# A change to a kernel

A Trainium2 kernel in Tile for eight cores. Each change is traced through the code before it is run; then its result is given, and at the end why.

## The reference

~~~python
import numpy as np
import jax
import jax.numpy as jnp
def _softmax(x, axis=-1):
    return jax.nn.softmax(x, axis=axis)
def _gelu(x):
    return jax.nn.gelu(x, approximate=True)
def _silu(x):
    return jax.nn.silu(x)
def _sigmoid(x):
    return jax.nn.sigmoid(x)
def _layernorm(x, axis=-1, eps=1e-05):
    m = jnp.mean(x, axis=axis, keepdims=True)
    v = jnp.var(x, axis=axis, keepdims=True)
    return (x - m) / jnp.sqrt(v + eps)
def _scatter_add(tgt, idx, src, axis=0):
    return tgt.at[idx].add(src)
def _segment_sum(src, seg, n):
    return jax.ops.segment_sum(src, seg, n)
kernel_name = 'mk_adj_preln_d4_adj_r2_e48ccd'
def setup_float32(seed: int=0):
    np.random.seed(seed)
    _w = jnp.asarray
    def _rec_inputs():
        import jax
        import jax.numpy as jnp
        _gk = jax.random.key(0)
        x = -0.0005207 + 1.001 * jax.random.normal(jax.random.fold_in(_gk, 1), (4096, 128), jnp.float32)
        _a = jax.random.bernoulli(jax.random.fold_in(_gk, 2), 0.000976562, (4096, 4096))
        _a = jnp.logical_or(_a, jnp.swapaxes(_a, -1, -2))
        _a = jnp.logical_or(_a, jnp.eye(4096, dtype=bool))
        _af = _a.astype(jnp.float32)
        _af = _af * jax.random.uniform(jax.random.fold_in(_gk, 3), (4096, 4096), jnp.float32, 0.05, 1)
        adj = _af
        return (x, adj)
    x, adj = _rec_inputs()
    def _L0_gnn_setup():
        import jax, jax.numpy as jnp
        import numpy as np
        N = 8192
        IN_DIM = 128
        OUT_DIM = 128
        def _message(X, A, W):
            deg = jnp.sum(A, axis=1, keepdims=True)
            A_norm = A / jnp.where(deg > 0, deg, 1.0)
            return A_norm @ X @ W
        key = jax.random.key(0)
        k1, k2, k3, k4 = jax.random.split(key, 4)
        X = jax.random.normal(k1, (N, IN_DIM), dtype=jnp.float32)
        A = jax.random.uniform(k2, (N, N), dtype=jnp.float32)
        W_in = jax.random.normal(k3, (IN_DIM, OUT_DIM), dtype=jnp.float32) / np.sqrt(IN_DIM)
        W_out = jax.random.normal(k4, (IN_DIM, OUT_DIM), dtype=jnp.float32) / np.sqrt(IN_DIM)
        return {'X': X, 'A': A, 'W_in': W_in, 'W_out': W_out}
    _L0_gnn_all = _L0_gnn_setup()
    _L0_gnn_in = {k: v for k, v in _L0_gnn_all.items() if k in ('W_in', 'W_out')}
    del _L0_gnn_all
    def _L1_gnn_setup():
        import jax, jax.numpy as jnp
        import numpy as np
        N, E, D = (4096, 4096, 128)
        key = jax.random.key(0)
        k1, k2 = jax.random.split(key)
        X = jax.random.normal(k1, (N, D), dtype=jnp.float32)
        H = jax.random.uniform(k2, (N, E), dtype=jnp.float32)
        return {'X': X, 'H': H}
    _L1_gnn_all = _L1_gnn_setup()
    _L1_gnn_in = {k: v for k, v in _L1_gnn_all.items() if k in ()}
    del _L1_gnn_all
    def _L2_gnn_setup():
        import jax, jax.numpy as jnp
        import numpy as np
        N = 8192
        F_IN = 128
        F_OUT = 128
        key = jax.random.key(0)
        k1, k2, k3 = jax.random.split(key, 3)
        x = jax.random.normal(k1, (N, F_IN), dtype=jnp.float32)
        adj = jax.random.uniform(k2, (N, N), dtype=jnp.float32)
        stdv = 1.0 / np.sqrt(F_OUT)
        w = jax.random.uniform(k3, (2 * F_IN, F_OUT), dtype=jnp.float32, minval=-stdv, maxval=stdv)
        return {'input': x, 'adj': adj, 'weight': w}
    _L2_gnn_all = _L2_gnn_setup()
    _L2_gnn_in = {k: v for k, v in _L2_gnn_all.items() if k in ('weight',)}
    del _L2_gnn_all
    def _L3_gnn_setup():
        import jax, jax.numpy as jnp
        import numpy as np
        N = 8192
        U = 128
        AVG_DEGREE = 32
        key = jax.random.key(0)
        kx, ka, kw = jax.random.split(key, 3)
        x = jax.random.normal(kx, (N, U), dtype=jnp.float32)
        adj = (jax.random.uniform(ka, (N, N)) < AVG_DEGREE / N).astype(jnp.float32)
        W = jax.random.normal(kw, (U, U), dtype=jnp.float32) * 0.05
        b = jnp.zeros((U,), dtype=jnp.float32)
        return {'x': x, 'adj': adj, 'W': W, 'b': b}
    _L3_gnn_all = _L3_gnn_setup()
    _L3_gnn_in = {k: v for k, v in _L3_gnn_all.items() if k in ('W', 'b')}
    del _L3_gnn_all
    return {'x': x, 'adj': adj, 'L0_gnn_W_in': _L0_gnn_in['W_in'], 'L0_gnn_W_out': _L0_gnn_in['W_out'], 'L2_gnn_weight': _L2_gnn_in['weight'], 'L3_gnn_W': _L3_gnn_in['W'], 'L3_gnn_b': _L3_gnn_in['b']}
def reference_float32(x, adj, L0_gnn_W_in, L0_gnn_W_out, L2_gnn_weight, L3_gnn_W, L3_gnn_b):
    import jax
    import jax.numpy as jnp
    def _L0_gnn_ref(X, A, W_in, W_out):
        import jax, jax.numpy as jnp
        import numpy as np
        N = 8192
        IN_DIM = 128
        OUT_DIM = 128
        def _message(X, A, W):
            deg = jnp.sum(A, axis=1, keepdims=True)
            A_norm = A / jnp.where(deg > 0, deg, 1.0)
            return A_norm @ X @ W
        X_in = _message(X, A, W_in)
        X_out = _message(X, A.T, W_out)
        return X_in + X_out
    def _L1_gnn_ref(X, H):
        import jax, jax.numpy as jnp
        import numpy as np
        N, E, D = (4096, 4096, 128)
        msg = jnp.matmul(H.T, X)
        inv_deg = 1.0 / H.sum(axis=0)
        inv_deg = jnp.where(jnp.isinf(inv_deg), 0.0, inv_deg)
        return msg * inv_deg[:, None]
    def _L2_gnn_ref(input, adj, weight):
        import jax, jax.numpy as jnp
        import numpy as np
        N = 8192
        F_IN = 128
        F_OUT = 128
        support = adj @ input
        h = jnp.concatenate([input, support], axis=1)
        return h @ weight
    def _L3_gnn_ref(x, adj, W, b):
        import jax, jax.numpy as jnp
        import numpy as np
        N = 8192
        U = 128
        AVG_DEGREE = 32
        adj = jax.lax.stop_gradient(adj)
        neigh1 = adj @ x
        x1 = jax.nn.swish(neigh1 @ W + b)
        neigh2 = adj @ x1
        x2 = jax.nn.swish(neigh2 @ W + b)
        return x2
    h = jnp.maximum(_layernorm(x, axis=-1), 0.0)
    x = x + _L0_gnn_ref(h, adj, L0_gnn_W_in, L0_gnn_W_out)
    h = jnp.maximum(_layernorm(x, axis=-1), 0.0)
    x = x + _L1_gnn_ref(h, adj)
    h = jnp.maximum(_layernorm(x, axis=-1), 0.0)
    x = x + _L2_gnn_ref(h, adj, L2_gnn_weight)
    h = jnp.maximum(_layernorm(x, axis=-1), 0.0)
    x = x + _L3_gnn_ref(h, adj, L3_gnn_W, L3_gnn_b)
    return x
_drawn_inputs = setup_float32
def setup_float32(seed=0):
    import zlib
    import numpy as np
    out = dict(_drawn_inputs(seed))
    spreads = {'L3_gnn_b': (0.0, 0.1)}
    factors = {}
    for name, (base, spread) in spreads.items():
        noise = np.random.default_rng([zlib.crc32(name.encode()), seed]).standard_normal(out[name].shape)
        drawn = base * np.exp(spread * noise) if base else spread * noise
        out[name] = jnp.asarray(drawn.astype(out[name].dtype))
    for name, factor in factors.items():
        out[name] = (out[name] * factor).astype(out[name].dtype)
    return out
def setup_inputs():
    return {k: jnp.asarray(v).astype(jnp.bfloat16) for k, v in setup_float32(0).items()}
def reference(**inputs):
    out = reference_float32(**{k: v.astype(jnp.float32) for k, v in inputs.items()})
    return jax.tree.map(lambda v: v.astype(jnp.bfloat16), out)
~~~

## The kernel

This version passes the check below.

~~~python
from concourse import mybir
from concourse.masks import make_identity
BF = mybir.dt.bfloat16
F32 = mybir.dt.float32
ALU = mybir.AluOpType
ACT = mybir.ActivationFunctionType
CORES = ("core_a", "core_b", "hbm")
G = [list(range(8))]
EPS = 1e-5
def input_shard_spec():
    return {"x": (CORES, None), "adj": (CORES, None)}
def kernel(tc, ins, outs):
    nc = tc.nc
    x, adj, out = ins["x"], ins["adj"], outs[0]
    from contextlib import ExitStack
    with ExitStack() as ctx:
        sb = ctx.enter_context(tc.sbuf_pool(name="sb", bufs=1))
        wk = ctx.enter_context(tc.sbuf_pool(name="wk", bufs=3))
        ps = ctx.enter_context(tc.psum_pool(name="ps", bufs=1))
        A0 = [sb.tile([128, 512], BF, name=f"A0_{b}") for b in range(4)]
        A = [None] + [sb.tile([128, 4, 512], BF, name=f"A{s}") for s in range(1, 8)]
        AT = [sb.tile([128, 2, 512], BF, name=f"AT{j}") for j in range(14)]
        S7 = sb.tile([128, 16, 128], BF, name="S7")
        AT7 = sb.tile([128, 2, 512, 2], BF, name="BT")
        xs = sb.tile([128, 4, 128], BF, name="xs")
        wio = sb.tile([128, 256], BF, name="wio")
        wa = sb.tile([128, 128], BF, name="wa")
        wb = sb.tile([128, 128], BF, name="wb")
        w3 = sb.tile([128, 128], BF, name="w3")
        b3 = sb.tile([128, 128], BF, name="b3")
        bb = sb.tile([128, 128], BF, name="bb")
        ones = sb.tile([128, 128], BF, name="ones")
        ftp = [sb.tile([128, 2, 128], BF, name=f"ftp{h}") for h in range(2)]
        ident = sb.tile([128, 128], BF, name="ident")
        ctx.enter_context(tc.manual_schedule(engines={mybir.EngineType.PE, mybir.EngineType.DVE, mybir.EngineType.Activation, mybir.EngineType.SP, mybir.EngineType.Pool}))
        nc.scalar.preload_act_table(ACT.Sqrt)
        make_identity(nc, ident[:])
        nc.sync.dma_start(out=xs[:], in_=x.rearrange("(p b) f -> p b f", b=4))
        av = adj.rearrange("(p b) j -> p b j", b=4)
        for b in range(4):
            nc.sync.dma_start(out=A0[b][:], in_=av[:, b, 0:512])
            if b == 1:
                nc.sync.dma_start(out=wio[:, 0:128], in_=ins["L0_gnn_W_in"][:, :])
                nc.sync.dma_start(out=wio[:, 128:256], in_=ins["L0_gnn_W_out"][:, :])
        for s in range(1, 8):
            nc.sync.dma_start(out=A[s][:], in_=av[:, :, s * 512:(s + 1) * 512])
        nc.sync.dma_start(out=S7[:], in_=adj.rearrange("(a g) (s k r) -> s k a g r", g=16, s=8, k=4)[7])
        nc.gpsimd.memset(b3[:], 0.0)
        nc.gpsimd.memset(ones[:], 1.0)
        for h in range(2):
            nc.gpsimd.memset(ftp[h][:], 0.0)
        warm = sb.tile([128, 512], BF, name="warm")
        nc.vector.memset(warm[:], 0.0)
        def bank(tag, bufs, shape=(128, 512), dt=F32):
            return ps.tile(list(shape), dt, name=tag, tag=tag, bufs=bufs)
        def keep_warm(n, cols=512):
            dump = bank("misc", 2)
            for _ in range(n):
                nc.tensor.matmul(dump[:, 0:cols], warm[:, 0:128], warm[:, 0:cols], start=True, stop=True)
        keep_warm(5)
        gall = sb.tile([128, 8, 516], BF, name="gall")
        rs0 = [sb.tile([128, 8, 258], BF, name=f"rs0_{h}") for h in range(2)]
        rs1 = [sb.tile([128, 8, 128], BF, name=f"rs1_{c}") for c in range(4)]
        h2a = [sb.tile([128, 8, 128], BF, name=f"h2a_{c}") for c in range(4)]
        h3a = [sb.tile([128, 8, 128], BF, name=f"h3a_{c}") for c in range(4)]
        x1a = [sb.tile([128, 8, 128], BF, name=f"x1a_{c}") for c in range(4)]
        fin = [sb.tile([128, 8, 256], BF, name=f"fin_{c}") for c in range(5)]
        bufs = [gall, *rs0, *rs1, *h2a, *h3a, *x1a, *fin]
        nsem = len(bufs)
        gi = sb.tile([128, 4, 129], BF, name="gi")
        go = sb.tile([128, 4, 129], BF, name="go")
        snd0 = [sb.tile([128, 8, 2, 129], BF, name=f"snd0_{h}") for h in range(2)]
        snd1 = [sb.tile([128, 8, 128], BF, name=f"snd1_{c}") for c in range(4)]
        h1 = [sb.tile([128, 128], BF, name=f"h1_{b}") for b in range(4)]
        h2 = [sb.tile([128, 128], BF, name=f"h2_{c}") for c in range(4)]
        h2T = [sb.tile([128, 128], BF, name=f"h2T_{c}") for c in range(4)]
        h3 = [sb.tile([128, 128], BF, name=f"h3_{c}") for c in range(4)]
        x1s = [sb.tile([128, 128], BF, name=f"x1s_{c}") for c in range(4)]
        xo = [sb.tile([128, 2, 128], BF, name=f"xo_{c}") for c in range(5)]
        xp = [sb.tile([128, 128], F32, name=f"xp_{b}") for b in range(4)]
        x1 = [sb.tile([128, 128], F32, name=f"x1_{b}") for b in range(4)]
        x2 = [sb.tile([128, 128], F32, name=f"x2_{b}") for b in range(4)]
        x3p = [sb.tile([128, 2, 128], F32, name=f"x3_{h}") for h in range(2)]
        x3 = [x3p[b // 2][:, b % 2, :] for b in range(4)]
        eps = sb.tile([128, 1], F32, name="eps")
        nc.vector.memset(eps[:], EPS)
        def layernorm_relu(dst, src):
            st = wk.tile([128, 6], F32, name="st", bufs=4)
            mv = wk.tile([128, 2], F32, name="mv", bufs=4)
            rstd = wk.tile([128, 1], F32, name="rstd", bufs=4)
            r = wk.tile([128, 128], F32, name="r", bufs=4)
            def variance():
                nc.vector.bn_aggr(mv[:], st[:])
                nc.scalar.activation(rstd[:], mv[:, 1:2], ACT.Sqrt, bias=eps[:])
            return [lambda: nc.vector.bn_stats(st[:], src),
                    variance,
                    lambda: nc.vector.tensor_scalar(r[:], src, mv[:, 0:1], 0.0, ALU.subtract, ALU.max),
                    lambda: nc.vector.reciprocal(rstd[:], rstd[:]),
                    lambda: nc.vector.tensor_scalar(dst, r[:], rstd[:], None, ALU.mult)]
        def weave(first, second=(), lag=0):
            first, second = list(first), list(second)
            for i in range(max(len(first), lag + len(second))):
                if i < len(first):
                    first[i]()
                if 0 <= i - lag < len(second):
                    second[i - lag]()
        h0 = sb.tile([128, 4, 128], BF, name="h0")
        h0T = sb.tile([128, 4, 128], BF, name="h0T")
        nc.vector.memset(gi[:, :, 128:129], 1.0)
        nc.vector.memset(go[:, :, 128:129], 1.0)
        st0 = wk.tile([128, 4, 6], F32, name="st0", bufs=1)
        mv0 = wk.tile([128, 4, 2], F32, name="mv0", bufs=1)
        rs = wk.tile([128, 4], F32, name="rs", bufs=1)
        nm = wk.tile([128, 2], F32, name="nm", bufs=1)
        r0 = wk.tile([128, 2, 128], F32, name="r0", bufs=1)
        for b in range(4):
            nc.vector.bn_stats(st0[:, b, :], xs[:, b, :])
        for b in range(4):
            nc.vector.bn_aggr(mv0[:, b, :], st0[:, b, :])
        nc.scalar.activation(rs[:], mv0[:, :, 1:2].rearrange("p b o -> p (b o)"), ACT.Sqrt, bias=eps[:])
        for b in range(2):
            nc.vector.tensor_scalar(r0[:, b, :], xs[:, b, :], mv0[:, b, 0:1], 0.0, ALU.subtract, ALU.max)
        nc.vector.reciprocal(rs[:], rs[:])
        nc.vector.scalar_tensor_tensor(nm[:], mv0[:, 2:4, 0:1].rearrange("p b o -> p (b o)"), -1.0, rs[:, 2:4], ALU.mult, ALU.mult)
        for b in range(2):
            nc.vector.tensor_scalar(h0[:, b, :], r0[:, b, :], rs[:, b:b + 1], None, ALU.mult)
        for b in range(2, 4):
            nc.scalar.activation(h0[:, b, :], xs[:, b, :], ACT.Relu, bias=nm[:, b - 2:b - 1], scale=rs[:, b:b + 1])
        def tile_of(s, bq, b):
            return A[s][:, b, bq:512:4] if s else A0[b][:, bq:512:4]
        def project(h):
            pt = bank("misc", 2, (128, 256), BF)
            for k in range(2):
                nc.tensor.transpose(pt[:, k * 128:(k + 1) * 128], h0[:, 2 * h + k, :], ident[:])
            nc.vector.tensor_copy(h0T[:, 2 * h:2 * h + 2, :], pt[:].rearrange("p (b f) -> p b f", b=2))
        def project2(h):
            pg = bank("med", 2)
            for k in range(2):
                nc.tensor.matmul(pg[:, k * 256:(k + 1) * 256], h0T[:, 2 * h + k, :], wio[:], start=True, stop=True)
            v = pg[:].rearrange("p (k w f) -> p k w f", k=2, w=2)
            nc.vector.tensor_copy(go[:, 2 * h:2 * h + 2, 0:128], v[:, :, 1, :])
            nc.scalar.copy(gi[:, 2 * h:2 * h + 2, 0:128], v[:, :, 0, :])
        with tc.collective(replica_groups=G, shared_outs=[t[:] for t in bufs], sems=nsem) as cc:
            sem = dict(zip([id(t) for t in bufs], cc.sems))
            def bcast(dst, src, part=slice(0, 128), **how):
                inc = cc.remote_dma_broadcast_einops(dst[part, :, :], src, remote_sem=sem[id(dst)], **how)
                cc.wait_inc(sem[id(dst)], inc, acquire=[dst[:]])
            AG = dict(repeat="R p f -> S p R f")
            A2A = dict(rearrange="R p S f -> S p R f")
            def partials(s, hb):
                pc = bank("med", 2, (128, 2, 129))
                for bb in range(2):
                    for b in range(4):
                        nc.tensor.matmul(pc[:, bb, :], tile_of(s, 2 * hb + bb, b), go[:, b, :], start=b == 0, stop=b == 3)
                if s == 7 and hb == 1:
                    nc.scalar.copy(snd0[hb][:, s, :, :], pc[:])
                else:
                    nc.vector.tensor_copy(snd0[hb][:, s, :, :], pc[:])
            def transposes(s, hb, eng):
                tp = bank("big", 4, (128, 2, 512), BF)
                for bb in range(2):
                    for b in range(4):
                        nc.tensor.transpose(tp[:, bb, b * 128:(b + 1) * 128], tile_of(s, 2 * hb + bb, b), ident[:])
                if eng == "v":
                    nc.vector.tensor_copy(AT[2 * s + hb][:], tp[:])
                else:
                    nc.scalar.copy(AT[2 * s + hb][:], tp[:])
            tp0 = [bank("big", 4, (128, 2, 512), BF) for _ in range(2)]
            for b in range(4):
                for bq in range(4):
                    nc.tensor.transpose(tp0[bq // 2][:, bq % 2, b * 128:(b + 1) * 128], tile_of(0, bq, b), ident[:])
            project(0)
            project(1)
            project2(0)
            project2(1)
            for hb in range(2):
                nc.scalar.copy(AT[hb][:], tp0[hb][:])
            transposes(1, 0, "s")
            transposes(1, 1, "s")
            bcast(gall, gi[:].rearrange("p b f -> p (b f)"), **AG)
            for s in range(8):
                if s > 5:
                    transposes(2, s - 6, "s")
                for hb in range(2):
                    partials(s, hb)
            for hb in range(2):
                bcast(rs0[hb], snd0[hb][:].rearrange("p s b f -> p s (b f)"), **A2A)
            def at(j):
                return AT[j // 2][:, j % 2, :] if j < 28 else AT7[:, j // 2 - 14, :, j % 2]
            def transposes7(h):
                i = S7[:].rearrange("p g r -> p (g r)").bitcast(F32).rearrange("p (g c h) -> p h g c", g=16, h=2)[:, h]
                o = AT7[:, h].rearrange("p n w -> p (n w)").bitcast(F32).rearrange("p (b a k) -> p k b a", b=4, k=4)
                nc.vector.transpose(o, i)
            rsum = sb.tile([128, 4, 129], F32, name="rsum")
            d0 = sb.tile([128, 4], F32, name="d0")
            inv0 = sb.tile([128, 4], F32, name="inv0")
            inv1 = sb.tile([128, 4], F32, name="inv1")
            z = sb.tile([128, 4], F32, name="z")
            def l0_sum(h):
                t4 = wk.tile([128, 4, 258], BF, name="t4", bufs=2)
                t2 = wk.tile([128, 2, 258], BF, name="t2", bufs=2)
                return [lambda: nc.vector.tensor_add(t4[:], rs0[h][:, 0:4, :], rs0[h][:, 4:8, :]),
                        lambda: nc.vector.tensor_add(t2[:], t4[:, 0:2, :], t4[:, 2:4, :]),
                        lambda: nc.vector.tensor_add(rsum[:, 2 * h:2 * h + 2, :].rearrange("p b f -> p (b f)"), t2[:, 0, :], t2[:, 1, :])]
            def l1_degrees():
                degc = rsum[:, :, 128:129].rearrange("p b o -> p (b o)")
                nc.gpsimd.tensor_scalar(z[:], degc, 0.0, None, ALU.is_equal)
                nc.gpsimd.tensor_add(inv1[:], degc, z[:])
                nc.vector.reciprocal(inv1[:], inv1[:])
                nc.gpsimd.tensor_scalar(z[:], z[:], -1.0, 1.0, ALU.mult, ALU.add)
                nc.gpsimd.tensor_mul(inv1[:], inv1[:], z[:])
            for i in range(8):
                transposes(3 + i // 2, i % 2, "s" if i % 2 else "v")
                if i in (2, 4):
                    transposes7(i // 2 - 1)
            nc.scalar.dma_start(out=wa[:], in_=ins["L2_gnn_weight"][0:128, :])
            nc.scalar.dma_start(out=wb[:], in_=ins["L2_gnn_weight"][128:256, :])
            nc.scalar.dma_start(out=w3[:], in_=ins["L3_gnn_W"][:, :])
            nc.scalar.dma_start(out=b3[0:1, :], in_=ins["L3_gnn_b"][None, :])
            nc.scalar.dma_start(out=bb[:], in_=ins["L3_gnn_b"][None, :].to_broadcast([128, 128]))
            def l0_degrees(h):
                degc = rsum[:, 2 * h:2 * h + 2, 128:129].rearrange("p b o -> p (b o)")
                return [lambda: nc.vector.scalar_tensor_tensor(d0[:, 2 * h:2 * h + 2], degc, 0.0, degc, ALU.is_le, ALU.max),
                        lambda: nc.vector.reciprocal(inv0[:, 2 * h:2 * h + 2], d0[:, 2 * h:2 * h + 2])]
            def l0_x(b):
                nc.gpsimd.tensor_scalar(xp[b][:], rsum[:, b, 0:128], inv0[:, b:b + 1], None, ALU.mult)
                nc.gpsimd.tensor_add(xp[b][:], xp[b][:], xs[:, b, :])
            acc = []
            rd = [wk.tile([128, 1], F32, name="rd", bufs=4) for _ in range(4)]
            rd1 = [wk.tile([128, 1], F32, name="rd1", bufs=4) for _ in range(4)]
            for b in range(4):
                acc.append(bank("big", 4, (128, 129)) if b < 2 else bank("med", 2, (128, 129)))
                for j in range(32):
                    nc.tensor.matmul(acc[b][:], at(j)[:, b * 128:(b + 1) * 128], gall[:, j // 4, (j % 4) * 129:(j % 4 + 1) * 129],
                                     start=j == 0, stop=j == 31)
            def row_degree(b):
                deg = acc[b][:, 128:129]
                return [lambda: nc.vector.tensor_scalar(rd1[b][:], deg, 0.0, None, ALU.is_le),
                        lambda: nc.vector.scalar_tensor_tensor(rd[b][:], deg, 1.0, rd1[b][:], ALU.mult, ALU.max),
                        lambda: nc.vector.reciprocal(rd[b][:], rd[b][:])]
            def l0_chain(b):
                return [lambda: nc.vector.scalar_tensor_tensor(x1[b][:], acc[b][:, 0:128], rd[b][:], xp[b][:], ALU.mult, ALU.add),
                        *layernorm_relu(h1[b][:], x1[b][:])]
            x0 = [lambda: nc.vector.scalar_tensor_tensor(xp[0][:], rsum[:, 0, 0:128], inv0[:, 0:1], xs[:, 0, :], ALU.mult, ALU.add)]
            steps = {**{f"p{h}": l0_sum(h) for h in range(2)}, **{f"g{h}": l0_degrees(h) for h in range(2)}, "x0": x0,
                     **{f"r{b}": row_degree(b) for b in range(4)}, **{f"c{b}": l0_chain(b) for b in range(4)},
                     "x1": [lambda: l0_x(1)], "x2": [lambda: l0_x(2), lambda: l0_x(3)]}
            for k in ("p0 p0 p0 p1 g0 r0 g0 x1 r0 p1 r0 x0 p1 c0 g1 r1 c0 g1 x2 x2 r1 c0 r1 c0 c1 c0 c1 c0 c1 r2 c1 r2 c1 r2 c1 "
                      "c2 c2 c2 r3 c2 r3 c2 r3 c2 c3 c3 c3 c3 c3 c3").split():
                steps[k].pop(0)()
            l1_degrees()
            def l1_mm(pbs, c, b):
                for s in range(8):
                    nc.tensor.matmul(pbs[s // 4][:, s % 4 * 128:(s % 4 + 1) * 128], tile_of(s, c, b), h1[b][:],
                                     start=b == 0 and s % 4 == 0, stop=b == 3, skip_group_check=True)
            def l1_send(pbs, c):
                for hs in range(2):
                    dst = snd1[c][:, hs * 4:hs * 4 + 4, :]
                    src = pbs[hs][:].rearrange("p (s f) -> p s f", s=4)
                    if hs == 0 and c != 2:
                        nc.vector.tensor_copy(dst, src)
                    else:
                        nc.scalar.copy(dst, src)
                bcast(rs1[c], snd1[c][:], **A2A)
            def l1_sum(c):
                sm = bank("misc", 2, (128, 128))
                for r in range(8):
                    nc.tensor.matmul(sm[:], ident[:], rs1[c][:, r, :], start=r == 0, stop=r == 7)
                return [lambda: nc.vector.scalar_tensor_tensor(x2[c][:], sm[:], inv1[:, c:c + 1], x1[c][:], ALU.mult, ALU.add),
                        *layernorm_relu(h2[c][:], x2[c][:]),
                        lambda: bcast(h2a[c], h2[c][:], **AG)]
            def l1_sum_vector(c):
                u4 = wk.tile([128, 4, 128], BF, name="u4", bufs=1)
                u2 = wk.tile([128, 2, 128], BF, name="u2", bufs=1)
                u1 = wk.tile([128, 128], F32, name="u1", bufs=1)
                return [lambda: nc.vector.tensor_add(u4[:], rs1[c][:, 0:4, :], rs1[c][:, 4:8, :]),
                        lambda: nc.vector.tensor_add(u2[:], u4[:, 0:2, :], u4[:, 2:4, :]),
                        lambda: nc.vector.tensor_add(u1[:], u2[:, 0, :], u2[:, 1, :]),
                        lambda: nc.vector.scalar_tensor_tensor(x2[c][:], u1[:], inv1[:, c:c + 1], x1[c][:], ALU.mult, ALU.add),
                        *layernorm_relu(h2[c][:], x2[c][:]),
                        lambda: bcast(h2a[c], h2[c][:], **AG)]
            def l2_own(c):
                tr = bank("med", 2, (128, 128), BF)
                nc.tensor.transpose(tr[:], h2[c][:], ident[:])
                nc.scalar.copy(h2T[c][:], tr[:])
            ROWS = [(128, slice(0, 128), slice(b, b + 1)) for b in range(4)]
            class Pass:
                def __init__(self, src, pieces, evac):
                    self.pieces = pieces
                    self.F = [bank("big", 4, (128, bs.stop - bs.start, w)) for w, _, bs in pieces]
                    self.done = [0] * len(pieces)
                    self.src = src
                    self.evac = evac
                    self.ft = [None] * len(pieces)
                def run(self, i, *cs, part=range(8)):
                    w, rows, bs = self.pieces[i]
                    for c in cs:
                        for r in part:
                            j = 4 * r + c
                            rhs = at(j).rearrange("q (b p) -> q b p", b=4)[:, bs, rows]
                            nc.tensor.matmul(self.F[i][:], self.src[c][:, r, :], rhs,
                                             start=self.done[i] == 0, stop=self.done[i] == 31)
                            self.done[i] += 1
                    if self.done[i] == 32 and w < 128:
                        self.ft[i] = ftp[bs.start // 2]
                        nc.vector.tensor_copy(self.ft[i][:, :, rows], self.F[i][:])
                    elif self.done[i] == 32:
                        self.ft[i] = wk.tile([128, bs.stop - bs.start, w], BF, name=f"ft{w}_{bs.stop - bs.start}", bufs=4)
                        if self.evac == "s":
                            nc.scalar.copy(self.ft[i][:], self.F[i][:])
                        elif self.evac == "g":
                            nc.gpsimd.tensor_copy(self.ft[i][:], self.F[i][:])
                        else:
                            nc.vector.tensor_copy(self.ft[i][:], self.F[i][:])
            pbs = {c: [bank("big", 4) for _ in range(2)] for c in range(2)}
            for b in range(3):
                for c in range(2):
                    l1_mm(pbs[c], c, b)
            for c in range(2):
                l1_mm(pbs[c], c, 3)
                l1_send(pbs[c], c)
            pb2 = [bank("big", 4) for _ in range(2)]
            for b in range(4):
                l1_mm(pb2, 2, b)
            l1_send(pb2, 2)
            weave(l1_sum_vector(0))
            pb3 = [bank("big", 4) for _ in range(2)]
            for b in range(2):
                l1_mm(pb3, 3, b)
            sum1 = l1_sum(1)
            for b in range(2, 4):
                l1_mm(pb3, 3, b)
            l1_send(pb3, 3)
            sum2 = l1_sum(2)
            weave(sum1, sum2, 3)
            l2 = Pass(h2a, ROWS, "s")
            l2_pn = {}
            def l2_mm(b):
                l2_pn[b] = bank("med", 2, (128, 128))
                nc.tensor.matmul(l2_pn[b][:], h2T[b][:], wa[:], start=True, stop=False)
                nc.tensor.matmul(l2_pn[b][:], l2.ft[b][:, 0, :], wb[:], start=False, stop=True)
            def l2_post(b):
                return [lambda: nc.vector.tensor_add(x3[b], l2_pn[b][:], x2[b][:]),
                        *layernorm_relu(h3[b][:], x3[b]),
                        lambda: bcast(h3a[b], h3[b][:], **AG)]
            EARLY, LATE = range(6), range(6, 8)
            l2.run(0, 0)
            l2.run(1, 0)
            weave(l1_sum(3))
            l2.run(2, 0)
            l2_own(0)
            l2.run(3, 0)
            l2.run(0, 1)
            l2_own(1)
            l2.run(1, 1)
            l2.run(2, 1)
            l2_own(2)
            l2.run(3, 1)
            l2.run(0, 2)
            l2_own(3)
            l2.run(0, 3)
            l2.run(1, 2, part=EARLY)
            l2_mm(0)
            l2.run(1, 2, part=LATE)
            l2.run(1, 3)
            l2.run(2, 2, part=EARLY)
            l2_mm(1)
            weave(l2_post(0), l2_post(1), 4)
            l2.run(2, 2, part=LATE)
            l2.run(2, 3)
            l2.run(3, 2, part=EARLY)
            l2_mm(2)
            l2.run(3, 2, part=LATE)
            l2.run(3, 3)
            l3 = Pass(h3a, ROWS, "v")
            l3.run(0, 0, part=EARLY)
            l2_mm(3)
            l3.run(0, 0, part=LATE)
            weave(l2_post(2), l2_post(3), 4)
            nc.scalar.preload_act_table(ACT.Silu)
            def l3_mm(pn, ft, bias):
                if bias:
                    nc.tensor.matmul(pn, ones[:], b3[:], start=True, stop=False)
                nc.tensor.matmul(pn, ft, w3[:], start=not bias, stop=True)
            def l3a_out(b):
                pn = bank("med", 2, (128, 128))
                l3_mm(pn[:], l3.ft[b][:, 0, :], b == 3)
                pre = pn
                if b < 3:
                    pre = wk.tile([128, 128], F32, name="pre")
                    nc.vector.tensor_add(pre[:], pn[:], bb[:])
                nc.scalar.activation(x1s[b][:], pre[:], ACT.Silu)
                bcast(x1a[b], x1s[b][:], **AG)
            l3.run(1, 0)
            l3.run(0, 1)
            l3.run(1, 1)
            l3.run(2, 0, 1)
            l3.run(0, 2)
            l3.run(1, 2)
            l3.run(0, 3)
            l3.run(1, 3)
            l3a_out(0)
            l3.run(2, 2)
            l3a_out(1)
            l3.run(2, 3)
            l3.run(3, 0)
            l3a_out(2)
            l3.run(3, 1, 2, 3)
            cuts = [(0, 0, 64), (0, 64, 128), (2, 0, 64), (2, 64, 96), (2, 96, 128)]
            l4 = Pass(x1a, [(hi - lo, slice(lo, hi), slice(b, b + 2)) for b, lo, hi in cuts], "v")
            l4.run(0, 0)
            l3a_out(3)
            def l3b_out(i):
                w, rows, bs = l4.pieces[i]
                pn = bank("med", 2, (128, 2, 128))
                sl = wk.tile([128, 2, 128], F32, name="sl")
                for k in range(2):
                    l3_mm(pn[:, k, :], l4.ft[i][:, k, :], True)
                nc.scalar.activation(sl[rows, :, :], pn[rows, :, :], ACT.Silu)
                nc.vector.tensor_add(xo[i][rows, :, :], sl[rows, :, :], x3p[bs.start // 2][rows, :, :])
                bcast(fin[i], xo[i][rows, :, :].rearrange("p k f -> p (k f)"), part=rows, **AG)
            def store(i, queue=nc.sync):
                w, rows, bs = l4.pieces[i]
                queue.dma_start(out=out.rearrange("(r p b) f -> p r b f", r=8, b=4)[rows, :, bs, :],
                                  in_=fin[i][rows, :, :].rearrange("p r (b f) -> p r b f", b=2))
            l4.run(1, 0)
            for c in range(1, 3):
                for i in range(2):
                    l4.run(i, c)
            l4.run(0, 3)
            l4.run(1, 3)
            l4.run(2, 0)
            l3b_out(0)
            store(0)
            l4.run(2, 1)
            l3b_out(1)
            store(1)
            l4.run(2, 2, 3)
            l4.run(3, 0)
            l4.run(3, 1)
            l3b_out(2)
            l4.run(3, 2, 3)
            l4.run(4, 0)
            l4.run(4, 1)
            l3b_out(3)
            store(3)
            l4.run(4, 2, 3)
            l3b_out(4)
            store(2, nc.scalar)
            store(4)
~~~

## The check

Each version is built for the chip and then run in the instruction-level simulator with its race detector on. The run must end, and the outputs must be finite and agree with the reference within bounds. A version can fail by a data race, a semaphore race, a deadlock, NaN or inf, wrong values, a read of memory that it has not written, or a refusal by the build. The simulator fills memory that was never written with NaN and refuses most reads of bytes that still belong to an earlier tile. Tile gives a tile its slot at its first write; tiles of one tag take their slots in the order in which the code first writes them, while other ready work may be reordered; a deadlock over slots is found when the kernel is built. The race detector takes semaphore waits and drains, with what follows from them, as order. Queue order serves between TensorE's matmuls and transposes, except in the row-tile case below; on another engine it does not order a compute instruction's write after an earlier compute instruction's read, whatever the distance. It also counts as data races, when nothing orders them, two engines on one PSUM bank and 32-partition quadrant, reads included; two matmuls from different row tiles of one tiling mode into one bank and quadrant; and two Pool instructions in which different Q7 cores both read or both write the same 16 partitions, the cores being counted from each operand's start partition. A wait on an engine's compute instruction covers its earlier compute instructions. Most reads of SBUF or PSUM bytes last written under another tensor's name are refused, padding included.

## Change 1, to the kernel above

~~~diff
--- before.py
+++ after.py
@@ -27,10 +27,10 @@
         wa = sb.tile([128, 128], BF, name="wa")
         wb = sb.tile([128, 128], BF, name="wb")
         w3 = sb.tile([128, 128], BF, name="w3")
-        b3 = sb.tile([128, 128], BF, name="b3")
+        b3 = sb.tile([128, 2, 128], BF, name="b3")
         bb = sb.tile([128, 128], BF, name="bb")
         ones = sb.tile([128, 128], BF, name="ones")
-        ftp = [sb.tile([128, 2, 128], BF, name=f"ftp{h}") for h in range(2)]
+        ftp = [sb.tile([128, 2, 128], BF, name=f"ftp{h}") for h in range(5)]
         ident = sb.tile([128, 128], BF, name="ident")
         ctx.enter_context(tc.manual_schedule(engines={mybir.EngineType.PE, mybir.EngineType.DVE, mybir.EngineType.Activation, mybir.EngineType.SP, mybir.EngineType.Pool}))
         nc.scalar.preload_act_table(ACT.Sqrt)
@@ -47,7 +47,7 @@
         nc.sync.dma_start(out=S7[:], in_=adj.rearrange("(a g) (s k r) -> s k a g r", g=16, s=8, k=4)[7])
         nc.gpsimd.memset(b3[:], 0.0)
         nc.gpsimd.memset(ones[:], 1.0)
-        for h in range(2):
+        for h in range(5):
             nc.gpsimd.memset(ftp[h][:], 0.0)
         warm = sb.tile([128, 512], BF, name="warm")
         nc.vector.memset(warm[:], 0.0)
@@ -216,7 +216,7 @@
             nc.scalar.dma_start(out=wa[:], in_=ins["L2_gnn_weight"][0:128, :])
             nc.scalar.dma_start(out=wb[:], in_=ins["L2_gnn_weight"][128:256, :])
             nc.scalar.dma_start(out=w3[:], in_=ins["L3_gnn_W"][:, :])
-            nc.scalar.dma_start(out=b3[0:1, :], in_=ins["L3_gnn_b"][None, :])
+            nc.scalar.dma_start(out=b3[0:1, :, :], in_=ins["L3_gnn_b"][None, None, :].to_broadcast([1, 2, 128]))
             nc.scalar.dma_start(out=bb[:], in_=ins["L3_gnn_b"][None, :].to_broadcast([128, 128]))
             def l0_degrees(h):
                 degc = rsum[:, 2 * h:2 * h + 2, 128:129].rearrange("p b o -> p (b o)")
@@ -302,8 +302,11 @@
                                              start=self.done[i] == 0, stop=self.done[i] == 31)
                             self.done[i] += 1
                     if self.done[i] == 32 and w < 128:
-                        self.ft[i] = ftp[bs.start // 2]
-                        nc.vector.tensor_copy(self.ft[i][:, :, rows], self.F[i][:])
+                        self.ft[i] = ftp[i]
+                        if i == len(self.pieces) - 1:
+                            nc.scalar.copy(self.ft[i][:, :, rows], self.F[i][:])
+                        else:
+                            nc.vector.tensor_copy(self.ft[i][:, :, rows], self.F[i][:])
                     elif self.done[i] == 32:
                         self.ft[i] = wk.tile([128, bs.stop - bs.start, w], BF, name=f"ft{w}_{bs.stop - bs.start}", bufs=4)
                         if self.evac == "s":
@@ -365,9 +368,11 @@
             l2.run(1, 3)
             l2.run(2, 2, part=EARLY)
             l2_mm(1)
-            weave(l2_post(0), l2_post(1), 4)
+            post0, post1 = l2_post(0), l2_post(1)
+            weave(post0, post1[:2], 4)
             l2.run(2, 2, part=LATE)
             l2.run(2, 3)
+            weave(post1[2:])
             l2.run(3, 2, part=EARLY)
             l2_mm(2)
             l2.run(3, 2, part=LATE)
@@ -380,7 +385,7 @@
             nc.scalar.preload_act_table(ACT.Silu)
             def l3_mm(pn, ft, bias):
                 if bias:
-                    nc.tensor.matmul(pn, ones[:], b3[:], start=True, stop=False)
+                    nc.tensor.matmul(pn, ones[:], b3[:, 0, :], start=True, stop=False)
                 nc.tensor.matmul(pn, ft, w3[:], start=not bias, stop=True)
             def l3a_out(b):
                 pn = bank("med", 2, (128, 128))
@@ -410,12 +415,16 @@
             l4 = Pass(x1a, [(hi - lo, slice(lo, hi), slice(b, b + 2)) for b, lo, hi in cuts], "v")
             l4.run(0, 0)
             l3a_out(3)
+            def l3b_bias():
+                pn = bank("med", 2, (128, 2, 128))
+                nc.tensor.matmul(pn[:], ones[:], b3[:], start=True, stop=False, skip_group_check=True)
+                return pn
             def l3b_out(i):
                 w, rows, bs = l4.pieces[i]
-                pn = bank("med", 2, (128, 2, 128))
+                pn = l4_pn[bs.start // 2]
                 sl = wk.tile([128, 2, 128], F32, name="sl")
                 for k in range(2):
-                    l3_mm(pn[:, k, :], l4.ft[i][:, k, :], True)
+                    nc.tensor.matmul(pn[:, k, :], l4.ft[i][:, k, :], w3[:], start=False, stop=True, skip_group_check=True)
                 nc.scalar.activation(sl[rows, :, :], pn[rows, :, :], ACT.Silu)
                 nc.vector.tensor_add(xo[i][rows, :, :], sl[rows, :, :], x3p[bs.start // 2][rows, :, :])
                 bcast(fin[i], xo[i][rows, :, :].rearrange("p k f -> p (k f)"), part=rows, **AG)
@@ -424,6 +433,7 @@
                 queue.dma_start(out=out.rearrange("(r p b) f -> p r b f", r=8, b=4)[rows, :, bs, :],
                                   in_=fin[i][rows, :, :].rearrange("p r (b f) -> p r b f", b=2))
             l4.run(1, 0)
+            l4_pn = [l3b_bias() for _ in range(2)]
             for c in range(1, 3):
                 for i in range(2):
                     l4.run(i, c)
~~~

### Trace

1. The hunks in order.
 - `b3` grows to `[128, 2, 128]` and `ftp` goes from 2 tiles to 5, in pool `sb`.
 - The memset loop covers 5 tiles.
 - The bias DMA writes `b3[0:1, :, :]` from a broadcast source.
 - The `Pass.run` evacuation uses `ftp[i]`, and the last piece goes through ACT.
 - `l2_post(1)` is split 2 + 5 around two `l2.run` calls.
 - `l3_mm` reads `b3[:, 0, :]`.
 - `l3b_bias` makes two `med` tiles, `l4_pn`, and `l3b_out` accumulates into `l4_pn[bs.start // 2]` with `start=False`.
 - The two bias matmuls are issued after `l4.run(1, 0)`.

2. `b3` and its DMA. `nc.gpsimd.memset(b3[:], 0.0)` writes all 128 × 256 elements. The ACT-queue DMA then writes partition 0, two copies of 128 bf16. The source has a step-0 dimension and the destination names each element once; the Trainium skill's DMA page allows a source to repeat. Source and destination are both bf16, so no cast is asked of a hardware-generated DMA. The DMA overlaps the memset's bytes and Tile orders the pair. Rows 1 to 127 stay zero, so `ones.T @ b3` gives the bias in every row of both halves. Growth here is 256 B and `ftp` adds 1536 B per partition. With the large tiles (A 28 KiB, AT 28 KiB, receive buffers about 68 KiB, sends about 16 KiB) and all others, the two pools come to about 198 KiB, close to but still below 208 KiB.

3. `ftp`. Five separate tiles are each fully zeroed by Pool before any use. In `run`, `w < 128` holds only for `l4`, whose `len(self.pieces)` is 5, so `ftp[i]` indexes 0..4. `ROWS` has w = 128 and takes the other branch. Piece 0 writes columns 0:64 of `ftp[0]`, piece 2 columns 0:64 of `ftp[2]`, piece 4 columns 96:128 of `ftp[4]`; the rest stays zero. The matmul reads `ft[:, k, :]`, all 128 columns, every one written under that name.

4. The ACT evacuation of piece 4. `nc.scalar.copy(self.ft[i][:, :, rows], self.F[i][:])` reads fp32 PSUM `[128, 2, 32]` and writes bf16 SBUF, which is legal for ACT. It follows Pool's memset of the tile and PE's 32nd matmul, both tracked. On ACT it stands after the Silu of `l3b_out(3)`, which depends only on earlier work, and before the Silu of `l3b_out(4)`, which needs it. No cycle. Copy is a filler function of every table set by the ScalarE page.

5. The split weave. `l2_post` has 7 entries: add, bn_stats, variance, subtract/max, reciprocal, mult, bcast. The first weave runs post0's seven, with post1's add and bn_stats at i = 4 and 5. After `l2.run(2, 2, part=LATE)` and `l2.run(2, 3)`, `post1[2:]` runs variance through bcast. Each entry is run once.
 Could a slot stall? `med`: `l2_mm(2)` takes the slot of `l2_pn[0]`, released by post0's add, and `l2_mm(3)` that of `l2_pn[1]`, released by post1's add; both adds are issued earlier. `st`, `mv`, `rstd` and `r` have 4 buffers, and post1's are first written before those of post2, so the order of creation is kept.
 Piece 2's ACT copy now precedes post1's Sqrt on ACT. It waits only for PE matmuls over `h2a[0..3]`, all broadcast before this region.

6. The later broadcast of `h3a[1]`. Could every core wait for another? Before its send, a core needs `h2a[2]` and `h2a[3]` from all cores, and their sends are issued in `l1_sum(2)` and `l1_sum(3)`, ahead of this point. The first reader of `h3a[1]`, `l3.run(0, 1)`, is after the send. The semaphore is still one per buffer with the same increment. No cycle.

7. `med` slots for `l4_pn`. The preceding users are `l3a_out(2)` and `l3a_out(3)`. The former's tile is released by DVE's `pre` add, the latter's by ACT's Silu (`pre = pn` for b == 3). Both are issued before the two bias matmuls, so PE's wait is met. Afterwards no line asks for `med`: `l3b_out` takes `l4_pn`. Two long-lived tiles in two slots starve nobody.

8. Accumulation. `nc.tensor.matmul(pn[:], ones[:], b3[:], start=True, stop=False, ...)` writes 256 fp32 columns, 1 KiB, in one bank. It clears the bank's bits in all four quadrants and then sets those of these 256 columns. Each later matmul has `start=False` and lands on set bits, so it adds. Does `stop=True` end that? The PSUM page says `last_mm` has no observable effect and the bits stay until the next `first_mm` there. None follows in either bank. `skip_group_check=True` is on all matmuls of these tiles.

9. Are the sums right? Bank 0: piece 0 adds rows 0:64 and zero elsewhere; piece 1 adds rows 64:128 and zero elsewhere. Bank 1: piece 2 adds 0:64, piece 3 adds 64:96, piece 4 adds 96:128. Had pieces shared one `ftp` per pair, rows 0:64 would have been counted again, but rows already added are zero in each later tile. Each row holds bias plus one product when ACT reads `pn[rows, :, :]`. `bs.start // 2` gives 0, 0, 1, 1, 1 and `k` selects the block within the pair, as in `x3p`.

10. Collision on a shared bank. `l3b_out(1)` writes all of `l4_pn[0]` while ACT may still read rows 0:64 for piece 0. Does anything order them? The write `pn[:, k, :]` overlaps those rows in the same tile, so Tile makes PE wait for ACT. The same holds for pieces 3 and 4 after 2 and 3. All matmuls use K = 128, so there are no row tiles. Different banks serve `F`.

11. Remaining reads. `sl` is written and read on the same rows; `xo`, `fin` and the stores are unchanged. `l4_pn` is assigned before the first `l3b_out` call. `l3_mm` with bias remains only for b == 3, on the `[128, 128]` slice.

12. Weighing. No fault was found. The riskiest new access is the `start=False` matmul into a bank already read after a `stop=True`; it closes on the single `start=True` of `l3b_bias`, the zeros in `ftp[i]`, and the tracked write-after-read on the same tile. Small doubt remains over the builder's handling of the doubly indexed broadcast source. The forecast is a pass.

Verdict before the run: it passes the check (chance of passing: 88 in 100).

### Result

The version passed the check.

## Why change 1 passed

A near version gave wrong values:

~~~text
AssertionError: relative error 3.026008e-01 > 2e-2
assert 0.3026008205799389 < 0.02
~~~

From that version to this one:

~~~diff
--- before.py
+++ after.py
@@ -31,5 +31,5 @@
         bb = sb.tile([128, 128], BF, name="bb")
         ones = sb.tile([128, 128], BF, name="ones")
-        ftp = [sb.tile([128, 2, 128], BF, name=f"ftp{h}") for h in range(2)]
+        ftp = [sb.tile([128, 2, 128], BF, name=f"ftp{h}") for h in range(5)]
         ident = sb.tile([128, 128], BF, name="ident")
         ctx.enter_context(tc.manual_schedule(engines={mybir.EngineType.PE, mybir.EngineType.DVE, mybir.EngineType.Activation, mybir.EngineType.SP, mybir.EngineType.Pool}))
@@ -48,5 +48,5 @@
         nc.gpsimd.memset(b3[:], 0.0)
         nc.gpsimd.memset(ones[:], 1.0)
-        for h in range(2):
+        for h in range(5):
             nc.gpsimd.memset(ftp[h][:], 0.0)
         warm = sb.tile([128, 512], BF, name="warm")
@@ -303,5 +303,5 @@
                             self.done[i] += 1
                     if self.done[i] == 32 and w < 128:
-                        self.ft[i] = ftp[bs.start // 2]
+                        self.ft[i] = ftp[i]
                         if i == len(self.pieces) - 1:
                             nc.scalar.copy(self.ft[i][:, :, rows], self.F[i][:])
~~~

Each pair of blocks now has one PSUM tile that takes the bias once, with `start=True`. Every piece then adds into all 128 rows of it with `start=False`. It could most easily have broken through the rows a piece must not touch: a row is right when Silu reads it only if the stationary tiles of the other pieces added by then are zero in that row. `self.ft[i] = ftp[i]`, with `nc.gpsimd.memset(ftp[h][:], 0.0)` over five tiles, keeps that.

The near version differs only there: `ftp[bs.start // 2]` with two tiles. Its order shows the damage. `l4.run(0, 3)` and `l4.run(1, 3)` fill both halves of `ftp[0]` before `l3b_out(0)`. So the matmuls of `l3b_out(0)` already add rows 64:128, and those of `l3b_out(1)` add them again. Silu reads bias plus twice the product for these rows of blocks 0 and 1: finite but wrong, as `relative error 3.026008e-01 > 2e-2` says. Pieces 2, 3 and 4 escape by order, since each is evacuated only after the previous output's matmuls were issued.

The kernel before the change could share the tile because each `l3b_out` took a fresh bank with its own bias start. The rule, that a matmul without `first_mm` adds where the bit is set, is the PSUM page's.

The trace in hindsight. Steps 8 and 9 decided it: one `start=True` per bank, bits left set, and zeros outside each piece's rows. Step 9 foresaw the near version's sharing but named only "rows 0:64 would have been counted again". Those rows had been read by Silu by then; the rows that reach the output wrong are 64:128 of blocks 0 and 1. The run settles the doubt left in step 12 about `ins["L3_gnn_b"][None, None, :].to_broadcast([1, 2, 128])`: it builds and gives the right bias. It also settles the slot questions of steps 5 and 7 at the build, and the reordering and collision questions of steps 5 and 10 in the simulator. No run on a chip is shown.

To carry over. When separate PSUM groups are merged into one accumulated tile, check that each partial stationary operand is zero outside its own rows at the time its matmul runs, including rows that a later piece has already filled in a shared buffer.
